# A change to a kernel

A Trainium2 kernel in raw Bass. Each change is traced through the code before it is run; then its result is given, and at the end why.

## The inputs

From the reference program:

~~~python
kernel_name = 'mk_xattn_ffn_d2_seqx_r4_788ec7'
~~~

The reference program's inputs, by name, type and shape:

~~~text
x: float32 [32, 128, 512]
ctx_2048: float32 [32, 128, 512]
L0_xattn_w: float32 [512]
L0_xattn_u: float32 [512]
L0_ffn_Wa: float32 [512, 1536]
L0_ffn_Wp: float32 [512, 512]
L0_ffn_w_std: float32 [16]
L0_ffn_w_rec: float32 [16]
L1_xattn_Wi: float32 [1536, 16]
L1_xattn_bi: float32 [16]
L1_xattn_Wf: float32 [1536, 16]
L1_xattn_bf: float32 [16]
L1_xattn_ln_scale: float32 [512]
L1_ffn_gate_w: float32 [512, 32]
L1_ffn_w_gate: float32 [32, 512, 192]
L1_ffn_w_up: float32 [32, 512, 192]
L1_ffn_w_down: float32 [32, 192, 512]
~~~

## The kernel

This version passes the check below. Parts that the changes do not touch are left out, as marked.

~~~python
from contextlib import ExitStack
import concourse.bass as bass
from concourse import mybir
F32 = mybir.dt.float32
BF16 = mybir.dt.bfloat16
F16 = mybir.dt.float16
U32 = mybir.dt.uint32
ALU = mybir.AluOpType
ACT = mybir.ActivationFunctionType
AX = mybir.AxisListType
P = 128
NEG = -1.0e30
K_SHIFT = 16.0
ROUND = 1.5 * 2.0 ** 23
U_CAP = 70.0
def build(nc, x, ctx_in, w, u, Wa, Wp, w_std, w_rec, Wi, bi, Wf, bf, ln_scale, gate_w, w_gate, w_up,
          w_down, out, NB=None, NE=None):
    B, T, D = x.shape
    H = w_std.shape[0]
    R = 8
    DH = D // H
    DS = DH - R
    KC = D // P
    E = gate_w.shape[1]
    INTER = w_gate.shape[2]
    I2 = INTER - P
    CAP = 2 * (B * T * 8 // E)
    assert T == P and H == 16 and DH == 32 and KC == 4 and E == 32 and INTER == 192
    nb, ne = NB or B, NE or E
    THRESH = 0.1
    QSCALE = float(DH) ** -0.5
    TOK = B * T
    GROUP = 2 * P
    SLOTS = E * CAP
    COLS = SLOTS // P
    WSC = 256.0
    acc_d = nc.dram_tensor("acc_scratch", [TOK + 3 * GROUP, D], F32, kind="Internal").ap()
    z_d = nc.dram_tensor("z_scratch", [TOK + GROUP, D], F32, kind="Internal").ap()
    slot_d = nc.dram_tensor("slot_scratch", [SLOTS + P, 2], U32, kind="Internal").ap()
    with ExitStack() as whole:
        def sem(name):
            return whole.enter_context(nc.semaphore(name))
        def sbw(name, shape, dt=F32):
            return whole.enter_context(nc.sbuf_tensor(name, shape, dt))
        ps = whole.enter_context(nc.psum_tensor("ps", [P, 8, 512], F32))
        counts = sbw("counts", [P, E], U32)
        with ExitStack() as ctx:
            def sb(name, shape, dt=F32):
                return ctx.enter_context(nc.sbuf_tensor(name, shape, dt))
# ... lines 50 to 279 left out
            def _(sp):
# ... lines 281 to 315 left out
                def load_x(i):
                    sp.wait_ge(x_free, 1)
                    sp.sem_inc(x_free, -1)
                    sp.dma_start(xt[:, :], x[bass.ds(i, 1)].rearrange("a p d -> p (a d)")).then_inc(x_loaded, 16)
                def load_ctx(i):
                    sp.wait_ge(ct_free, 1)
                    sp.sem_inc(ct_free, -1)
                    sp.dma_start(ct[:, :], ctx_in[bass.ds(i, 1)].rearrange("a p d -> p (a d)")).then_inc(ctx_loaded, 16)
                def store(i):
                    sp.wait_ge(x3_go, 1)
                    sp.sem_inc(x3_go, -1)
                    sp.dma_start(acc_d[bass.ds(i * P, P), :], x3[:, :]).then_inc(x3_stored, 16)
                load_x(1)
                load_ctx(1)
                load_x(2)
                with sp.Fori(1, nb - 2) as i:
                    load_ctx(i + 1)
                    load_x(i + 2)
# ... lines 334 to 343 left out
            def _(pool):
# ... lines 345 to 402 left out
                def weigh_keys():
                    pool.wait_ge(e_ready, 1)
                    pool.sem_inc(e_ready, -1)
                    pool.tensor_tensor(gg[:, :, :], gam[:, :, :], ex[:, :, :], ALU.mult).then_inc(g_ready, 1)
                    pool.tensor_tensor(cc[:, :, :], zc[:, :, :], ex[:, :, :], ALU.mult).then_inc(c_ready, 1)
# ... lines 408 to 423 left out
                def minus_running_max():
                    pool.wait_ge(m_ready, 1)
                    pool.sem_inc(m_ready, -1)
                    for r in range(4):
                        pool.tensor_tensor(bd[0:H, r, :, :], ind[:, r, :].unsqueeze(2).to_broadcast([H, 4, T]),
                                           ncmx[:, :].unsqueeze(1).to_broadcast([H, 4, T]), ALU.mult).then_inc(bd_ready, 1)
# ... lines 430 to 438 left out
                def store_pairs():
                    pool.wait_ge(pairs_ready, 1)
                    pool.sem_inc(pairs_ready, -1)
                    for k in range(8):
                        pool.indirect_dma_start(out=slot_d[:, :], out_offset=bass.IndirectOffsetOnAxis(ap=slots[:, k:k + 1], axis=0),
                                                in_=pair[:, k, :], in_offset=None).then_inc(pairs_stored, 16)
                pool.wait_ge(tabs_ready, 1)
                pool.sem_inc(tabs_ready, -1)
                def pairs_done(n):
                    pool.wait_ge(pairs_stored, n * (16 * 8))
                    pool.sem_inc(pairs_free, 1)
# ... lines 450 to 466 left out
                weigh_keys()
                step(True, False, None, True)
                step(True, True, None, True)
                with pool.Fori(2, nb - 1) as i:
                    step(True, True, i - 1, True)
                step(True, True, nb - 2, False)
                step(False, True, nb - 1, False)
                store_pairs()
                pairs_done(nb)
# ... lines 476 to 478 left out
            def _(act):
# ... lines 480 to 502 left out
                def exp_k():
                    act.wait_ge(kT_ps, 1)
                    act.sem_inc(kT_ps, -1)
                    act.activation(ex[:, :, :].rearrange("p k t -> p (k t)"), ps[:, 3, :], ACT.Exp,
                                   bias=nshift[:, :]).then_inc(e_ready, 1)
                def vT_copy():
                    act.wait_ge(cT_ps, 1)
                    act.sem_inc(cT_ps, -1)
                    act.activation(vT[:, :, :].rearrange("p k t -> p (k t)"), ps[:, 0, :], ACT.Copy).then_inc(vT_ready, 1)
                def xnT_copy():
                    act.wait_ge(xnT_ps, 1)
                    act.sem_inc(xnT_ps, -1)
                    act.activation(xnT[:, :, :].rearrange("p k t -> p (k t)"), ps[:, 3, :], ACT.Copy).then_inc(xnT_ready, 1)
                def k_copy():
                    act.wait_ge(k_ps, 1)
                    act.sem_inc(k_ps, -1)
                    act.activation(ks[:, :, :].rearrange("p k t -> p (k t)"), ps[:, 1, :], ACT.Copy).then_inc(k_ready, 1)
                def v_copy():
                    act.wait_ge(v_ps, 1)
                    act.sem_inc(v_ps, -1)
                    act.activation(vs[:, :], ps[:, 2, :], ACT.Copy).then_inc(v_ready, 1)
# ... lines 524 to 531 left out
                def pT_copy(r):
                    act.wait_ge(pT_ps_act, 1)
                    act.sem_inc(pT_ps_act, -1)
                    bank = (2, 0, 1, 3)[r]
                    act.activation(pT[:, r, :, :].rearrange("p c t -> p (c t)"), ps[:, bank, :], ACT.Copy)\
                       .then_inc(pT_ready_act, 1)
                def oT_copy():
                    act.wait_ge(oT_ps, 1)
                    act.sem_inc(oT_ps, -1)
                    act.activation(oT[:, :, :].rearrange("p k t -> p (k t)"), ps[:, 0, :], ACT.Copy).then_inc(oT_ready, 1)
                def qT_copy():
                    act.wait_ge(qT_ps, 1)
                    act.sem_inc(qT_ps, -1)
                    act.activation(qT[:, :, :].rearrange("p k t -> p (k t)"), ps[:, 4, :], ACT.Copy).then_inc(qT_ready, 1)
# ... lines 546 to 559 left out
                def efm_part():
                    act.wait_ge(fm_ready, 1)
                    act.sem_inc(fm_ready, -1)
                    act.activation(efm[:, :], fm[:, :], ACT.Exp, scale=-1.0).then_inc(efm_ready, 1)
                def exp_log_d(rs):
                    for r in rs:
                        act.wait_ge(l_ps, 1)
                        act.sem_inc(l_ps, -1)
                        act.activation(dm[:, r, :, :].rearrange("p c t -> p (c t)"), ps[:, (4, 6)[r % 2], :],
                                       ACT.Exp).then_inc(d_ready, 1)
                def squares():
                    act.wait_ge(hc_ready, 1)
                    act.sem_inc(hc_ready, -1)
                    act.activation(hsq[:, :, :], hc[:, :, :], ACT.Square).then_inc(hsq_ready, 1)
# ... lines 574 to 580 left out
                def zT_copy(i):
                    act.wait_ge(zT_ps, 1)
                    act.sem_inc(zT_ps, -1)
                    act.activation(zT[:, :, :].rearrange("p k t -> p (k t)"), ps[:, 6, :], ACT.Copy).then_inc(zT_ready, 1)
                    act.dma_start(z_d[bass.ds(i * P, P), :], zn[:, :]).then_inc(zn_stored, 16)
                def router_exp():
                    act.wait_ge(nmx_ready, 1)
                    act.sem_inc(nmx_ready, -1)
                    act.activation(er[:, :], ps[:, 7, 0:E], ACT.Exp, bias=nmx[:, :]).then_inc(er_ready, 1)
                def x1_copy():
                    act.wait_ge(x1_go, 1)
                    act.sem_inc(x1_go, -1)
                    act.activation(x1[:, :], x1n[:, :], ACT.Copy).then_inc(x1_ready, 1)
# ... lines 594 to 644 left out
                xnT_copy()
                step(True, False, None, True)
                step(True, True, 0, True)
                with act.Fori(2, nb - 1) as i:
                    step(True, True, i - 1, True)
                step(True, True, nb - 2, False)
                step(False, True, nb - 1, False)
            @block.tensor
            def _(pe):
                pe.wait_ge(const_ready, 1)
                pe.sem_inc(const_ready, -1)
                def turn(bank, src, signal):
                    for c in range(4):
                        m = pe.transpose(ps[:, bank, c * P:(c + 1) * P], src(c), ident[:, :])
                    m.then_inc(signal, 1)
                def k_turn():
                    pe.wait_ge(kn_ready, 1)
                    pe.sem_inc(kn_ready, -1)
                    turn(3, lambda c: kn[:, c * P:(c + 1) * P], kT_ps)
                def ctx_turn():
                    pe.wait_ge(ctx_loaded, 16)
                    pe.sem_inc(ctx_loaded, -16)
                    turn(0, lambda c: ct[:, c * P:(c + 1) * P], cT_ps)
                def y_turn():
                    pe.wait_ge(y_ready, 1)
                    pe.sem_inc(y_ready, -1)
                    turn(7, lambda c: yy[:, c, :], yT_ps)
                def xn_turn():
                    pe.wait_ge(xn_ready, 1)
                    pe.sem_inc(xn_ready, -1)
                    turn(3, lambda c: xn[:, c * P:(c + 1) * P], xnT_ps)
# ... lines 676 to 682 left out
                def q():
                    pe.wait_ge(xnT_ready, 1)
                    pe.sem_inc(xnT_ready, -1)
                    head_product(0, q_ps)
                def k():
                    head_product(1, k_ps)
                    pe.wait_ge(q_ready, 1)
                    pe.sem_inc(q_ready, -1)
                def v():
                    for k in range(KC):
                        m = pe.matmul(ps[:, 2, :], xnT[:, k, :], wv[:, k, :], start=(k == 0), stop=(k == KC - 1))
                    m.then_inc(v_ps, 1)
                def scores(r):
                    bank = (3, 0, 1, 3)[r]
                    pe.matmul(ps[:, bank, :], identb[:, :], mask_ts[:, :, :].rearrange("p a t -> p (a t)"),
                              start=True, stop=False, skip_group_check=True)
                    for c in range(4):
                        m = pe.matmul(ps[:, bank, c * T:(c + 1) * T], qs[32 * r:32 * r + 32, c, :],
                                      ks[32 * r:32 * r + 32, c, :], start=False, stop=True, skip_group_check=True)
                    m.then_inc(s_ps, 1)
                def p_turn(r):
                    pe.wait_ge(p_ready, 1)
                    pe.sem_inc(p_ready, -1)
                    bank = (2, 0, 1, 3)[r]
                    turn(bank, lambda c: pr[:, r, c, :], (pT_ps_dve, pT_ps_act)[r % 2])
# ... lines 708 to 716 left out
                def o_turn():
                    pe.wait_ge(on_ready, 1)
                    pe.sem_inc(on_ready, -1)
                    turn(0, lambda c: on[:, c * P:(c + 1) * P], oT_ps)
                def project():
                    pe.wait_ge(oT_ready, 1)
                    pe.sem_inc(oT_ready, -1)
                    for k in range(KC):
                        m = pe.matmul(ps[:, 1, :], oT[:, k, :], wp[:, k, :], start=(k == 0), stop=(k == KC - 1))
                    m.then_inc(att_ps, 1)
                def query_turn():
                    pe.wait_ge(qn_ready, 1)
                    pe.sem_inc(qn_ready, -1)
                    turn(4, lambda c: qn[:, c * P:(c + 1) * P], qT_ps)
                def gates():
# ... lines 732 to 735 left out
                    for j in range(2):
                        for k in range(KC):
                            m = pe.matmul(ps[0:48, 4, 0:T], wg[:, j, k, :], (qT, kT2)[j][:, k, :],
                                          start=(j == 0 and k == 0), stop=(j == 1 and k == KC - 1))
                    m.then_inc(g_ps, 1)
                def qk(r):
                    for c in range(4):
                        m = pe.matmul(ps[:, (5, 7)[r % 2], c * T:(c + 1) * T], kT2[32 * r:32 * r + 32, c, :],
                                      qT[32 * r:32 * r + 32, c, :], start=True, stop=True)
                    m.then_inc(qk_ps, 1)
                def log_d(r):
                    lb = (4, 6)[r % 2]
                    pe.wait_ge(bd_ready, 1)
                    pe.sem_inc(bd_ready, -1)
                    pe.matmul(ps[:, lb, :], identb[:, :], mask_st[:, :, :].rearrange("p a t -> p (a t)"),
                              start=True, stop=False, skip_group_check=True)
                    pe.matmul(ps[:, lb, :], ar[:, :], bd[:, r, :, :].rearrange("h c t -> h (c t)"),
                              start=False, stop=True, skip_group_check=True).then_inc(l_ps, 1)
                def head_sums():
                    pe.wait_ge(efm_ready, 1)
# ... lines 756 to 763 left out
                def z_turn():
                    pe.wait_ge(zn_ready, 1)
                    pe.sem_inc(zn_ready, -1)
                    turn(6, lambda c: zn[:, c * P:(c + 1) * P], zT_ps)
                def router():
                    pe.wait_ge(zT_ready, 1)
                    pe.sem_inc(zT_ready, -1)
                    for k in range(KC):
                        m = pe.matmul(ps[:, 7, 0:E], zT[:, k, :], gw[:, k, :], start=(k == 0), stop=(k == KC - 1))
                    m.then_inc(rl_ps, 1)
                def places():
                    pe.wait_ge(sel_ready, 1)
                    pe.sem_inc(sel_ready, -1)
                    pe.matmul(ps[:, 7, 64:64 + E], ustrict[:, :], selb[:, :], start=True, stop=False)
                    pe.matmul(ps[:, 7, 64:64 + E], onesb[:, :], selacc[:, :], start=False, stop=True).then_inc(pos_ps, 1)
                def step(ab, cd, ahead):
                    if cd:
# ... lines 781 to 844 left out
                q()
                step(True, False, True)
                step(True, True, True)
                with pe.Fori(2, nb - 1):
                    step(True, True, True)
                step(True, True, False)
                step(False, True, False)
                pe.wait_ge(sel_ready, 1)
                pe.sem_inc(sel_ready, -1)
                pe.matmul(ps[:, 7, 0:E], onesb[:, :], selacc[:, :], start=True, stop=True).then_inc(cnt_ps, 1)
            @block.vector
            def _(dve):
# ... lines 857 to 898 left out
                def stats(n, src):
                    dve.bn_stats(st[n][:, :], src).then_inc(dve_step, 1)
                    dve.wait_ge(dve_step, 1)
                    dve.sem_inc(dve_step, -1)
                    dve.bn_aggr(mv[n][:, :], st[n][:, :]).then_inc((st0, st1, st2, st3)[n], 1)
                def norm(n, src, dst, signal):
                    dve.wait_ge((rs0, rs1, rs2, rs3)[n], 1)
                    dve.sem_inc((rs0, rs1, rs2, rs3)[n], -1)
                    dve.tensor_scalar(dst, src, mv[n][:, 0:1], rstd[n][:, 0:1], ALU.subtract, ALU.mult).then_inc(signal, 1)
                def flat(t):
                    return t[:, :, :].rearrange("p k t -> p (k t)")
                def key_stats():
                    dve.wait_ge(x_loaded, 16)
                    dve.sem_inc(x_loaded, -16)
                    stats(0, xt[:, :])
                def key_norm():
                    norm(0, xt[:, :], kn[:, :], kn_ready)
# ... lines 916 to 983 left out
                def wkv_ratio():
                    dve.reciprocal(rden[:, :, :], cc[:, :, :]).then_inc(dve_step, 1)
                    dve.wait_ge(dve_step, 1)
                    dve.sem_inc(dve_step, -1)
                    dve.tensor_tensor(yy[:, :, :], cv[:, :, :], rden[:, :, :], ALU.mult).then_inc(y_ready, 1)
# ... lines 989 to 996 left out
                def q_copy():
                    dve.wait_ge(q_ps, 1)
                    dve.sem_inc(q_ps, -1)
                    dve.tensor_copy(flat(qs), ps[:, 0, :]).then_inc(q_ready, 1)
                def row_max(r):
                    dve.wait_ge(s_ps, 1)
                    dve.sem_inc(s_ps, -1)
                    bank = (3, 0, 1, 3)[r]
                    dve.tensor_reduce(nm[:, r, :], ps[:, bank, :].rearrange("p (c t) -> p c t", c=4), AX.X, ALU.max,
                                      negate=True).then_inc(nm_ready, 1)
                def pT_copy(r):
                    dve.wait_ge(pT_ps_dve, 1)
                    dve.sem_inc(pT_ps_dve, -1)
                    bank = (2, 0, 1, 3)[r]
                    dve.tensor_copy(pT[:, r, :, :].rearrange("p c t -> p (c t)"), ps[:, bank, :]).then_inc(pT_ready_dve, 1)
# ... lines 1012 to 1057 left out
                def wide(t, n):
                    return t[:, :].unsqueeze(2).to_broadcast([P, H, n])
# ... lines 1060 to 1095 left out
                def head_var():
                    dve.wait_ge(hsq_ready, 1)
                    dve.sem_inc(hsq_ready, -1)
                    dve.tensor_reduce(hvar[:, :], hsq[:, :, :], AX.X, ALU.add).then_inc(hvar_ready, 1)
                def head_norm():
                    dve.wait_ge(hrs_ready, 1)
                    dve.sem_inc(hrs_ready, -1)
                    dve.tensor_tensor(hn[:, :, :], hc[:, :, :], wide(hrs, DH), ALU.mult).then_inc(hn_ready, 1)
                def third_stats():
                    dve.wait_ge(x3_ready, 1)
                    dve.sem_inc(x3_ready, -1)
                    dve.sem_inc(x3_go, 1)
                    stats(3, x3[:, :])
                def third_norm():
                    dve.wait_ge(zn_stored, 16)
                    dve.sem_inc(zn_stored, -16)
                    norm(3, x3[:, :], zn[:, :], zn_ready)
                def router_max():
                    dve.wait_ge(rl_ps, 1)
                    dve.sem_inc(rl_ps, -1)
                    dve.tensor_reduce(nmx[:, :], ps[:, 7, 0:E], AX.X, ALU.max, negate=True).then_inc(nmx_ready, 1)
                def choose():
                    dve.wait_ge(er_ready, 1)
                    dve.sem_inc(er_ready, -1)
                    dve.max(top[:, :], er[:, :]).then_inc(dve_step, 1)
                    dve.wait_ge(dve_step, 1)
                    dve.sem_inc(dve_step, -1)
                    dve.match_replace(er2[:, :], top[:, :], er[:, :], -1.0).then_inc(dve_step, 1)
                    dve.wait_ge(dve_step, 1)
                    dve.sem_inc(dve_step, -1)
                    dve.tensor_scalar(sel[:, :], er2[:, :], 0.0, None, ALU.is_lt)
                    dve.tensor_scalar(selb[:, :], er2[:, :], 0.0, None, ALU.is_lt).then_inc(sel_ready, 1)
                def take_places():
                    dve.wait_ge(pos_ps, 1)
                    dve.sem_inc(pos_ps, -1)
                    dve.tensor_copy(pos[:, :], ps[:, 7, 64:64 + E])
                    dve.tensor_tensor(selacc[:, :], selacc[:, :], selb[:, :], ALU.add)
                def make_pairs():
                    dve.tensor_reduce(s8[:, :], top[:, :], AX.X, ALU.add).then_inc(dve_step, 1)
                    dve.wait_ge(dve_step, 1)
                    dve.sem_inc(dve_step, -1)
                    dve.reciprocal(r8[:, :], s8[:, :]).then_inc(dve_step, 1)
                    dve.wait_ge(dve_step, 1)
                    dve.sem_inc(dve_step, -1)
                    dve.tensor_scalar(wsel[:, :], er[:, :], r8[:, :], 1.0 / WSC, ALU.mult, ALU.mult).then_inc(dve_step, 1)
                    dve.wait_ge(dve_step, 1)
                    dve.sem_inc(dve_step, -1)
                    dve.scalar_tensor_tensor(kept[:, :], pos[:, :], float(CAP), sel[:, :], ALU.is_lt, ALU.mult)
                    dve.tensor_scalar(key3[:, :], pos[:, :], 0.5 - P / 2, 1.0 / P, ALU.add, ALU.mult).then_inc(dve_step, 1)
                    dve.wait_ge(dve_step, 1)
                    dve.sem_inc(dve_step, -1)
                    dve.scalar_tensor_tensor(key2[:, :], pos[:, :], float(COLS), slot1[:, :], ALU.mult, ALU.add)
                    dve.tensor_scalar(key3[:, :], key3[:, :], ROUND, None, ALU.add).then_inc(dve_step, 1)
                    dve.wait_ge(dve_step, 1)
                    dve.sem_inc(dve_step, -1)
                    dve.tensor_scalar(key3[:, :], key3[:, :], ROUND, 1.0 - P * COLS, ALU.subtract, ALU.mult).then_inc(dve_step, 1)
                    dve.wait_ge(dve_step, 1)
                    dve.sem_inc(dve_step, -1)
                    dve.tensor_tensor(key[:, :], key2[:, :], key3[:, :], ALU.add).then_inc(dve_step, 1)
                    dve.wait_ge(dve_step, 1)
                    dve.sem_inc(dve_step, -1)
                    dve.tensor_tensor(key2[:, :], key[:, :], kept[:, :], ALU.mult).then_inc(dve_step, 1)
                    dve.wait_ge(dve_step, 1)
                    dve.sem_inc(dve_step, -1)
                    dve.max(keys[:, :], key2[:, :]).then_inc(dve_step, 1)
                    dve.wait_ge(dve_step, 1)
                    dve.sem_inc(dve_step, -1)
                    dve.tensor_scalar(miss[:, :], keys[:, :], 0.0, trash[:, :], ALU.is_equal, ALU.mult).then_inc(dve_step, 1)
                    dve.wait_ge(dve_step, 1)
                    dve.sem_inc(dve_step, -1)
                    dve.wait_ge(pairs_free, 1)
                    dve.sem_inc(pairs_free, -1)
                    dve.scalar_tensor_tensor(slots[:, :], miss[:, :], -1.0, keys[:, :], ALU.add, ALU.add)
                    dve.tensor_copy(pair[:, :, 0], tok_f[:, :].to_broadcast([P, 8]))
                    for k in range(8):
                        a = dve.scalar_tensor_tensor(junk[:, k, :], key2[:, :], keys[:, k:k + 1], wsel[:, :], ALU.is_equal,
                                                     ALU.mult, accum_out=pair[:, k, 1:2].bitcast(F32))
                    a.then_inc(dve_step, 1)
                    dve.wait_ge(dve_step, 1)
                    dve.sem_inc(dve_step, -1)
                    dve.tensor_scalar(tok_f[:, :], tok_f[:, :], float(T), None, ALU.add).then_inc(pairs_ready, 1)
                def step(ab, cd, pairs, ahead):
                    if cd:
                        stats(2, x2[:, :])
                    if pairs:
                        take_places()
                    if cd:
                        norm(2, x2[:, :], qn[:, :], qn_ready)
                    if ab:
                        q_copy()
                    if ahead:
                        key_stats()
                    if pairs:
                        make_pairs()
                    if ahead:
                        key_norm()
                    if cd:
                        gate_sums()
                        decayed_scores((0, 1))
                    if ahead:
                        wkv_terms()
                        wkv_scans()
                    if cd:
                        decayed_scores((2, 3))
                    if ab:
                        row_max(0)
                        row_max(1)
                    if ahead:
                        wkv_ratio()
                    if cd:
                        normalize_heads()
                    if ab:
                        row_max(2)
                    if cd:
                        head_mean()
                    if ab:
                        pT_copy(0)
                        row_max(3)
                    if cd:
                        head_var()
                        head_norm()
                    if ab:
                        pT_copy(2)
                    if ahead:
                        first_residual()
                    if cd:
                        third_stats()
                    if ahead:
                        norm(1, x1n[:, :], xn[:, :], xn_ready)
                    if cd:
                        third_norm()
                    if ab:
                        divide_by_row_sums()
                    if cd:
                        router_max()
                        choose()
                    if ab:
                        add_attention()
                    if ahead:
                        dve.sem_inc(x1_go, 1)
                wkv_terms()
                wkv_scans()
                wkv_ratio()
                first_residual()
                norm(1, x1n[:, :], xn[:, :], xn_ready)
                dve.sem_inc(x1_go, 1)
                step(True, False, False, True)
                step(True, True, False, True)
                with dve.Fori(2, nb - 1):
                    step(True, True, True, True)
                step(True, True, True, False)
                step(False, True, True, False)
                take_places()
                make_pairs()
                dve.sem_inc(sel_ready, 1)
                dve.wait_ge(cnt_ps, 1)
                dve.sem_inc(cnt_ps, -1)
                dve.tensor_scalar(cntf[:, :], ps[:, 7, 0:E], float(CAP), 1.0, ALU.min, ALU.max).then_inc(dve_step, 1)
                dve.wait_ge(dve_step, 1)
                dve.sem_inc(dve_step, -1)
                dve.tensor_copy(counts[:, :], cntf[:, :]).then_inc(dve_step, 1)
                dve.wait_ge(dve_step, 1)
                dve.sem_inc(dve_step, -1)
                dve.wait_ge(zn_stored, 16)
                dve.sem_inc(zn_stored, -16)
                dve.wait_ge(pairs_free, 1)
                dve.sem_inc(pairs_free, -1)
        with ExitStack() as ctx:
            def sb(name, shape, dt=F32):
                return ctx.enter_context(nc.sbuf_tensor(name, shape, dt))
            NGRP = CAP // GROUP
            USUAL = NGRP // 2 + 1
            YBUF = 3
            ident = sb("ident2", [P, P])
            zero_i = sb("zero_i", [P, P])
            wst = sb("wst", [P, KC, 2, INTER])
            wdst = sb("wdst", [P, 2, D])
            wh = sb("wh", [P, 2, KC, 2 * INTER], F16)
            wl = sb("wl", [P, 2, KC, 2 * INTER], F16)
            dh = sb("dh", [P, 2, 2, D], F16)
            dl = sb("dl", [P, 2, 2, D], F16)
            slot_t = sb("slot_t", [P, COLS, 2], U32)
            rows_now = sb("rows_now", [P, 2], U32)
            wts_now = sb("wts_now", [P, 2])
            m_add = sb("m_add", [P, YBUF, 2], U32)
            xg = [sb(f"xg{b}", [P, 2, D]) for b in range(USUAL)]
            xh = sb("xh", [P, KC, GROUP], F16)
            xl = sb("xl", [P, KC, GROUP], F16)
            s1 = sb("s1", [P, GROUP])
            s2 = sb("s2", [I2, GROUP])
            h1 = sb("h1", [P, GROUP])
            h2 = sb("h2", [I2, GROUP])
            hh1 = sb("hh1", [P, GROUP], F16)
            hx2 = sb("hx2", [P, GROUP], F16)
            hl1 = sb("hl1", [P, GROUP], F16)
            y = sb("y", [P, YBUF, 2, D])
            w_loaded = sem("w_loaded")
            w_staged = sem("w_staged")
            hi_ready = sem("hi_ready")
            hi_down_ready = sem("hi_down_ready")
            slots_loaded = sem("slots_loaded")
            wh_ready0 = sem("wh_ready0")
            wh_ready1 = sem("wh_ready1")
            landed = [sem(f"rows_landed{b}") for b in range(USUAL)]
            rows_free = [sem(f"rows_free{b}") for b in range(USUAL)]
            rows_ps_act = sem("rows_ps_act")
            rows_ps_dve = sem("rows_ps_dve")
            xh_low_k = sem("xh_low_k")
            xh_low_k_pe = sem("xh_low_k_pe")
            xh_high_k_pe = sem("xh_high_k_pe")
            xl_ready = sem("xl_ready")
            gate2_ps = sem("gate2_ps")
            gate_ps = sem("gate_ps")
            up_ps = sem("up_ps")
            s2_ready = sem("s2_ready")
            s_ready = sem("s_ready")
            hx2_ready = sem("hx2_ready")
            hh1_ready = sem("hh1_ready")
            hl1_ready = sem("hl1_ready")
            y_ps = sem("y_ps")
            wy_ready = [sem(f"wy_ready{h}") for h in range(2)]
            added = [[sem(f"added{k}_{h}") for h in range(2)] for k in range(YBUF)]
            copied = sem("copied")
            id_ready = sem("id_ready")
            slots_ready = sem("slots_ready")
            all_added = sem("all_added")
            wh_ready = (wh_ready0, wh_ready1)
            block2 = ctx.enter_context(nc.Block())
            PARTS = ((0, 2 * P, 0, P), (2 * P, 2 * INTER, P, INTER))
            def in_parts(t, j, c0, c1):
                return t[:, j, :, c0:c1].rearrange("p k (s n) -> p k s n", s=2)
            def pairs_of_experts(eng, expert):
                with eng.Fori(0, ne // 2 - 1) as i:
                    for j in range(2):
                        expert(2 * i + j, j, True)
                for j in range(2):
                    expert(ne - 2 + j, j, j == 0)
            def count_of(eng, e):
                return eng.value_load(counts[0:1, bass.ds(e, 1)], min_val=1, max_val=CAP)
            def y_buffer(g):
                return YBUF - 1 if g == 0 else g % 2
            def written_out_groups(eng, n, group):
                for g in range(2, USUAL):
                    with eng.If(n > g * GROUP):
                        group(g, g)
                with eng.If(n > USUAL * GROUP):
                    with eng.Fori(USUAL, NGRP) as g:
                        with eng.If(n > g * GROUP):
                            group(g, 1)
            @block2.sync
            def _(sp):
                def load(e):
                    for n, src in enumerate((w_gate, w_up)):
                        sp.dma_start(wst[:, :, n, :], src[bass.ds(e, 1)].rearrange("a (k p) n -> p (a k) n", p=P)).then_inc(w_loaded, 16)
                    v_ = w_down[bass.ds(e, 1)].rearrange("a i d -> (a i) d")
                    sp.dma_start(wdst[:, 0, :], v_[0:P, :]).then_inc(w_loaded, 16)
                    sp.dma_start(wdst[0:I2, 1, :], v_[P:INTER, :]).then_inc(w_loaded, 16)
                sp.dma_start(slot_t[:, :, :], slot_d[0:SLOTS, :].rearrange("(p s) c -> p s c", p=P)).then_inc(slots_loaded, 16)
                load(0)
                with sp.Fori(1, ne) as e:
                    sp.wait_ge(w_staged, 1)
                    sp.sem_inc(w_staged, -1)
                    load(e)
                sp.wait_ge(w_staged, 1)
                sp.sem_inc(w_staged, -1)
                sp.wait_ge(all_added, 1)
                sp.sem_inc(all_added, -1)
                sp.dma_start(out.rearrange("b t d -> (b t) d"), acc_d[0:TOK, :]).then_inc(copied, 16)
                sp.wait_ge(copied, 16)
            @block2.gpsimd
            def _(pool):
                def gather(b, rows):
                    pool.wait_ge(rows_free[b], 1)
                    pool.sem_inc(rows_free[b], -1)
                    for h in range(2):
                        pool.indirect_dma_start(out=xg[b][:, h, :], out_offset=None, in_=z_d[:, :],
                                                in_offset=bass.IndirectOffsetOnAxis(ap=rows(h), axis=0)).then_inc(landed[b], 16)
                n_added = [pool.alloc_register(f"n_scattered{k}") for k in range(YBUF)]
                for k in range(YBUF):
                    pool.reg_mov(n_added[k], 0)
                def scatter(k, h):
                    pool.indirect_dma_start(out=acc_d[:, :], out_offset=bass.IndirectOffsetOnAxis(ap=m_add[:, k, h:h + 1], axis=0),
                                            in_=y[:, k, h, :], in_offset=None, compute_op=ALU.add).then_inc(added[k][h], 16)
                def add_rows(k):
                    pool.reg_add(n_added[k], n_added[k], 16)
                    for h in range(2):
                        pool.wait_ge(wy_ready[h], 1)
                        pool.sem_inc(wy_ready[h], -1)
                        scatter(k, h)
                def first_scatter(k):
                    pool.reg_add(n_added[k], n_added[k], 16)
                    for h in range(2):
                        scatter(k, h)
                def earlier_experts_added():
                    n_ = [pool.snap(n_added[k], min_val=16, max_val=16 * (E * NGRP + 2)) for k in range(YBUF)]
                    for k in range(YBUF):
                        for h in range(2):
                            pool.wait_ge(added[k][h], n_[k])
                def gather_group(e, g, b):
                    col = e * (CAP // P) + 2 * g
                    gather(b, lambda h: slot_t[:, col + h, 0:1])
                def expert(e):
                    gather_group(e, 1, 1)
                    add_rows(y_buffer(0))
                    n = pool.value_load(counts[0:1, e:e + 1], min_val=1, max_val=CAP)
                    with pool.If(n > 2 * GROUP):
                        gather_group(e, 2, 2)
                    if e + 1 < ne:
                        gather_group(e + 1, 0, 0)
                    earlier_experts_added()
                    add_rows(y_buffer(1))
                    for g in range(2, USUAL - 1):
                        with pool.If(n > g * GROUP):
                            with pool.If(n > (g + 1) * GROUP):
                                gather_group(e, g + 1, g + 1)
                            add_rows(y_buffer(g))
                    with pool.If(n > (USUAL - 1) * GROUP):
                        add_rows(y_buffer(USUAL - 1))
                    for g in range(USUAL, NGRP):
                        with pool.If(n > g * GROUP):
                            gather_group(e, g, 1)
                            add_rows(y_buffer(g))
                pool.memset(zero_i[:, :], 0.0)
                for t_ in (hh1, hx2, hl1):
                    pool.memset(t_[:, :], 0.0)
                pool.memset(dh[:, 1, :, :], 0.0)
                pool.memset(dl[:, 1, :, :], 0.0)
                pool.memset(y[:, :, :, :], 0.0)
                pool.memset(wts_now[:, :], 0.0)
                for n, t_ in enumerate((rows_now[:, :], m_add[:, 0, :], m_add[:, 1, :], m_add[:, 2, :])):
                    pool.iota(t_.bitcast(mybir.dt.int32), pattern=[[P, 2]], base=TOK + n % 3 * GROUP, channel_multiplier=1).then_inc(pool_step, 1)
                    pool.wait_ge(pool_step, 1)
                    pool.sem_inc(pool_step, -1)
                pool.affine_select(out=ident[:, :], in_=zero_i[:, :], compare_op=ALU.not_equal, fill=1.0, base=0,
                                   pattern=[[-1, P]], channel_multiplier=1).then_inc(pool_step, 1)
                pool.wait_ge(pool_step, 1)
                pool.sem_inc(pool_step, -1)
                pool.sem_inc(id_ready, 2)
                for b in range(USUAL):
                    pool.sem_inc(rows_free[b], 1)
                first_scatter(y_buffer(0))
                pool.wait_ge(slots_loaded, 16)
                pool.sem_inc(slots_loaded, -16)
                pool.sem_inc(slots_ready, 1)
                gather_group(0, 0, 0)
                first_scatter(1)
                first_scatter(0)
                for e in range(ne):
                    expert(e)
                add_rows(y_buffer(0))
            @block2.tensor
            def _(pe):
                n_landed = [pe.alloc_register(f"n_landed{b}") for b in range(USUAL)]
                for b in range(USUAL):
                    pe.reg_mov(n_landed[b], 0)
                def turn(b):
                    pe.reg_add(n_landed[b], n_landed[b], 32)
                    pe.wait_ge(landed[b], pe.snap(n_landed[b], min_val=32, max_val=32 * E * NGRP))
                    for bank, signal in ((0, rows_ps_act), (1, rows_ps_dve)):
                        for n in range(2):
                            k = 2 * bank + n
                            for h in range(2):
                                c0 = n * GROUP + h * P
                                m = pe.transpose(ps[:, bank, c0:c0 + P], xg[b][:, h, k * P:(k + 1) * P], ident[:, :])
                        m.then_inc(signal, 1)
                def down(j, b=None):
                    pe.wait_ge(hx2_ready, 2)
                    pe.sem_inc(hx2_ready, -2)
                    for h in range(2):
                        o, t = ps[:, 5 + h, :], slice(h * P, h * P + P)
                        m = pe.matmul(o, hx2[:, t], dh[:, j, 1, :], start=True, stop=False)
                        if h == 0 and b is not None:
                            m.then_inc(rows_free[b], 1)
                        pe.matmul(o, hx2[0:I2, t], dl[0:I2, j, 1, :], start=False, stop=False)
                    pe.wait_ge(hh1_ready, 1)
                    pe.sem_inc(hh1_ready, -1)
                    for h in range(2):
                        o, t = ps[:, 5 + h, :], slice(h * P, h * P + P)
                        pe.matmul(o, hh1[:, t], dh[:, j, 0, :], start=False, stop=False)
                        pe.matmul(o, hh1[:, t], dl[:, j, 0, :], start=False, stop=False)
                    pe.wait_ge(hl1_ready, 1)
                    pe.sem_inc(hl1_ready, -1)
                    for h in range(2):
                        o, t = ps[:, 5 + h, :], slice(h * P, h * P + P)
                        pe.matmul(o, hl1[:, t], dh[:, j, 0, :], start=False, stop=True).then_inc(y_ps, 1)
                def gate_up(j):
                    def with_xh(c0, dst):
                        for k in range(KC):
                            pe.matmul(ps[:, dst, 0:GROUP], wh[:, j, k, c0:c0 + P], xh[:, k, :], start=(k == 0), stop=False)
                            pe.matmul(ps[:, dst, 0:GROUP], wl[:, j, k, c0:c0 + P], xh[:, k, :], start=False, stop=False)
                    def with_xl(c0, dst, signal):
                        for k in range(KC):
                            m = pe.matmul(ps[:, dst, 0:GROUP], wh[:, j, k, c0:c0 + P], xl[:, k, :], start=False,
                                          stop=(k == KC - 1))
                        m.then_inc(signal, 1)
                    pe.wait_ge(xh_low_k_pe, 1)
                    pe.sem_inc(xh_low_k_pe, -1)
                    pe.wait_ge(xh_high_k_pe, 1)
                    pe.sem_inc(xh_high_k_pe, -1)
                    with_xh(2 * P, 3)
                    with_xh(0, 2)
                    pe.wait_ge(xl_ready, 1)
                    pe.sem_inc(xl_ready, -1)
                    with_xl(2 * P, 3, gate2_ps)
                    with_xl(0, 2, gate_ps)
                    with_xh(P, 4)
                    with_xl(P, 4, up_ps)
                def expert(e, j, more):
                    turn(0)
                    down(1 - j, 0)
                    pe.wait_ge(wh_ready[j], 1)
                    pe.sem_inc(wh_ready[j], -1)
                    gate_up(j)
                    def group(g, b):
                        turn(b)
                        down(j, b)
                        gate_up(j)
                    group(1, 1)
                    n = count_of(pe, e)
                    written_out_groups(pe, n, group)
                pe.wait_ge(id_ready, 1)
                pe.sem_inc(id_ready, -1)
                pe.sem_inc(hx2_ready, 2)
                pe.sem_inc(hh1_ready, 1)
                pe.sem_inc(hl1_ready, 1)
                pairs_of_experts(pe, expert)
                down(1)
            @block2.scalar
            def _(act):
                n_added = [act.alloc_register(f"n_added{k}") for k in range(YBUF)]
                for k in range(YBUF):
                    act.reg_mov(n_added[k], 0)
                def split_gate_up(j):
                    act.wait_ge(w_loaded, 64)
                    act.sem_inc(w_loaded, -64)
                    for c0, c1, n0, n1 in PARTS:
                        a = act.activation(in_parts(wh, j, c0, c1), wst[:, :, :, n0:n1], ACT.Copy, scale=WSC)
                    a.then_inc(hi_ready, 1)
                def split_down(j):
                    act.activation(dh[:, j, 0, :], wdst[:, 0, :], ACT.Copy, scale=WSC)
                    act.activation(dh[I2:2 * I2, j, 1, :], wdst[0:I2, 1, :], ACT.Copy, scale=WSC)
                    act.activation(dh[0:I2, j, 1, :], wdst[0:I2, 1, :], ACT.Copy, scale=WSC).then_inc(hi_down_ready, 1)
                def all_scattered(k):
                    act.reg_add(n_added[k], n_added[k], 16)
                    n_ = act.snap(n_added[k], min_val=16, max_val=16 * (E * NGRP + 2))
                    for h in range(2):
                        act.wait_ge(added[k][h], n_)
                def weigh(k):
                    all_scattered(k)
                    act.activation(m_add[:, k, :], rows_now[:, :], ACT.Copy)
                    for h in range(2):
                        act.wait_ge(y_ps, 1)
                        act.sem_inc(y_ps, -1)
                        act.activation(y[:, k, h, :], ps[:, 5 + h, :], ACT.Copy, scale=wts_now[:, h:h + 1])\
                           .then_inc((wy_ready[0], act_step)[h], 1)
                    act.wait_ge(act_step, 1)
                    act.sem_inc(act_step, -1)
                    act.sem_inc(wy_ready[1], 1)
                def note(col):
                    act.activation(rows_now[:, :], slot_t[:, bass.ds(col, 2), 0], ACT.Copy)
                    act.activation(wts_now[:, :], slot_t[:, bass.ds(col, 2), 1].bitcast(F32), ACT.Copy).then_inc(act_step, 1)
                    act.wait_ge(act_step, 1)
                    act.sem_inc(act_step, -1)
                def group(col, k, split=None):
                    act.wait_ge(rows_ps_act, 1)
                    act.sem_inc(rows_ps_act, -1)
                    act.activation(xh[:, 0:2, :], ps[:, 0, :].rearrange("p (k t) -> p k t", k=2), ACT.Copy).then_inc(xh_low_k, 1)
                    if split is not None:
                        split()
                    weigh(k)
                    note(col)
                    act.wait_ge(gate2_ps, 1)
                    act.sem_inc(gate2_ps, -1)
                    act.activation(s2[:, :], ps[0:I2, 3, 0:GROUP], ACT.Silu, scale=1.0 / WSC).then_inc(s2_ready, 1)
                    act.wait_ge(gate_ps, 1)
                    act.sem_inc(gate_ps, -1)
                    act.activation(s1[:, :], ps[:, 2, 0:GROUP], ACT.Silu, scale=1.0 / WSC).then_inc(s_ready, 1)
                def expert(e, j, more):
                    c0 = e * (CAP // P)
                    group(c0, y_buffer(0), (lambda: split_gate_up(1 - j)) if more else None)
                    group(c0 + 2, y_buffer(1), (lambda: split_down(1 - j)) if more else None)
                    n = count_of(act, e)
                    with act.Fori(1, NGRP // 2) as two:
                        for g in range(2):
                            with act.If(n > two * (2 * GROUP) + g * GROUP):
                                group(c0 + two * 4 + 2 * g, y_buffer(2 + g))
                act.preload_act_table_set("silu_and_others")
                split_gate_up(0)
                split_down(0)
                act.wait_ge(id_ready, 1)
                act.sem_inc(id_ready, -1)
                act.wait_ge(slots_ready, 1)
                act.sem_inc(slots_ready, -1)
                pairs_of_experts(act, expert)
                weigh(y_buffer(0))
                for k in range(YBUF):
                    all_scattered(k)
                act.sem_inc(all_added, 1)
            @block2.vector
            def _(dve):
                def split_low(j):
                    dve.wait_ge(hi_ready, 1)
                    dve.sem_inc(hi_ready, -1)
                    for c0, c1, n0, n1 in PARTS:
                        dve.scalar_tensor_tensor(in_parts(wl, j, c0, c1), wst[:, :, :, n0:n1], WSC, in_parts(wh, j, c0, c1),
                                                 ALU.mult, ALU.subtract)
                def split_low_down(j):
                    dve.wait_ge(hi_down_ready, 1)
                    dve.sem_inc(hi_down_ready, -1)
                    dve.scalar_tensor_tensor(dl[:, j, 0, :], wdst[:, 0, :], WSC, dh[:, j, 0, :], ALU.mult, ALU.subtract)
                    dve.scalar_tensor_tensor(dl[0:I2, j, 1, :], wdst[0:I2, 1, :], WSC, dh[0:I2, j, 1, :],
                                             ALU.mult, ALU.subtract).then_inc(dve_step, 1)
                    dve.wait_ge(dve_step, 1)
                    dve.sem_inc(dve_step, -1)
                    dve.sem_inc(wh_ready[j], 1)
                    dve.sem_inc(w_staged, 1)
                def gated(up, s, hi, hi_signal, full, low, low_signal):
                    dve.scalar_tensor_tensor(hi, up, 1.0 / WSC, s, ALU.mult, ALU.mult).then_inc(hi_signal, 1)
                    dve.scalar_tensor_tensor(full, up, 1.0 / WSC, s, ALU.mult, ALU.mult).then_inc(dve_step, 1)
                    dve.wait_ge(dve_step, 1)
                    dve.sem_inc(dve_step, -1)
                    dve.tensor_tensor(low, full, hi, ALU.subtract).then_inc(low_signal, 1)
                def group(split=None):
                    dve.wait_ge(rows_ps_dve, 1)
                    dve.sem_inc(rows_ps_dve, -1)
                    dve.tensor_copy(xh[:, 2:4, :], ps[:, 1, :].rearrange("p (k t) -> p k t", k=2)).then_inc(xh_high_k_pe, 1)
                    dve.wait_ge(xh_low_k, 1)
                    dve.sem_inc(xh_low_k, -1)
                    dve.sem_inc(xh_low_k_pe, 1)
                    dve.tensor_tensor(xl[:, 0:2, :], ps[:, 0, :].rearrange("p (k t) -> p k t", k=2), xh[:, 0:2, :],
                                      ALU.subtract).then_inc(dve_step, 1)
                    dve.wait_ge(dve_step, 1)
                    dve.sem_inc(dve_step, -1)
                    dve.tensor_tensor(xl[:, 2:4, :], ps[:, 1, :].rearrange("p (k t) -> p k t", k=2), xh[:, 2:4, :],
                                      ALU.subtract).then_inc(xl_ready, 1)
                    if split is not None:
                        split()
                    dve.wait_ge(s2_ready, 1)
                    dve.sem_inc(s2_ready, -1)
                    gated(ps[I2:2 * I2, 3, 0:GROUP], s2[:, :], hx2[0:I2, :], hx2_ready, h2[:, :], hx2[I2:2 * I2, :], hx2_ready)
                    dve.wait_ge(s_ready, 1)
                    dve.sem_inc(s_ready, -1)
                    dve.wait_ge(up_ps, 1)
                    dve.sem_inc(up_ps, -1)
                    gated(ps[:, 4, 0:GROUP], s1[:, :], hh1[:, :], hh1_ready, h1[:, :], hl1[:, :], hl1_ready)
                def expert(e, j, more):
                    group((lambda: split_low(1 - j)) if more else None)
                    group((lambda: split_low_down(1 - j)) if more else None)
                    n = count_of(dve, e)
                    written_out_groups(dve, n, lambda g, b: group())
                split_low(0)
                split_low_down(0)
                pairs_of_experts(dve, expert)
_INS = ['x', 'ctx_2048', 'L0_xattn_w', 'L0_xattn_u', 'L0_ffn_Wa', 'L0_ffn_Wp', 'L0_ffn_w_std', 'L0_ffn_w_rec',
        'L1_xattn_Wi', 'L1_xattn_bi', 'L1_xattn_Wf', 'L1_xattn_bf', 'L1_xattn_ln_scale', 'L1_ffn_gate_w',
        'L1_ffn_w_gate', 'L1_ffn_w_up', 'L1_ffn_w_down']
def kernel(**inputs):
    import numpy as _np
    import concourse.bacc as _bacc
    from concourse import mybir as _mybir
    from concourse.bass_utils import run_bass_kernel_spmd as _run
    nc = _bacc.Bacc("TRN2", target_bir_lowering=False, num_devices=1)
    arrays, args = {}, []
    for name in _INS:
        a = _np.ascontiguousarray(inputs[name])
        arrays[f"in_{name}_dram"] = a
        args.append(nc.dram_tensor(f"in_{name}_dram", a.shape, _mybir.dt.from_np(a.dtype), kind="ExternalInput").ap())
    out = nc.dram_tensor("out_0_dram", (32, 128, 512), _mybir.dt.float32, kind="ExternalOutput").ap()
# ... lines 1664 to 1667 left out
~~~

## The check

Each version is built for the chip and then run in the instruction-level simulator with its race detector on. The run must end, and the outputs must be finite and agree with the reference within bounds. A version can fail by a data race, a semaphore race, a deadlock, NaN or inf, wrong values, a read of memory that it has not written, or a refusal by the build. The simulator fills memory that was never written with NaN and refuses most reads of bytes that still belong to an earlier tile.

## Change 1, to the kernel above

~~~diff
--- before.py
+++ after.py
@@ -1291,6 +1291,8 @@
             y = sb("y", [P, YBUF, 2, D])
             w_loaded = sem("w_loaded")
             w_staged = sem("w_staged")
+            up_go = sem("up_go")
+            down_go = sem("down_go")
             hi_ready = sem("hi_ready")
             hi_down_ready = sem("hi_down_ready")
             slots_loaded = sem("slots_loaded")
@@ -1341,18 +1343,27 @@
                 with eng.If(n > USUAL * GROUP):
                     with eng.Fori(USUAL, NGRP) as g:
                         with eng.If(n > g * GROUP):
-                            group(g, 1)
+                            group(g, 2)
             @block2.sync
             def _(sp):
-                def load(e):
+                def load(e, paced=True):
                     for n, src in enumerate((w_gate, w_up)):
+                        if n and paced:
+                            sp.wait_ge(up_go, 1)
+                            sp.sem_inc(up_go, -1)
                         sp.dma_start(wst[:, :, n, :], src[bass.ds(e, 1)].rearrange("a (k p) n -> p (a k) n", p=P)).then_inc(w_loaded, 16)
+                    if paced:
+                        sp.wait_ge(down_go, 1)
+                        sp.sem_inc(down_go, -1)
                     v_ = w_down[bass.ds(e, 1)].rearrange("a i d -> (a i) d")
                     sp.dma_start(wdst[:, 0, :], v_[0:P, :]).then_inc(w_loaded, 16)
                     sp.dma_start(wdst[0:I2, 1, :], v_[P:INTER, :]).then_inc(w_loaded, 16)
                 sp.dma_start(slot_t[:, :, :], slot_d[0:SLOTS, :].rearrange("(p s) c -> p s c", p=P)).then_inc(slots_loaded, 16)
-                load(0)
-                with sp.Fori(1, ne) as e:
+                load(0, paced=False)
+                sp.wait_ge(w_staged, 1)
+                sp.sem_inc(w_staged, -1)
+                load(1, paced=False)
+                with sp.Fori(2, ne) as e:
                     sp.wait_ge(w_staged, 1)
                     sp.sem_inc(w_staged, -1)
                     load(e)
@@ -1395,25 +1406,30 @@
                     col = e * (CAP // P) + 2 * g
                     gather(b, lambda h: slot_t[:, col + h, 0:1])
                 def expert(e):
-                    gather_group(e, 1, 1)
-                    add_rows(y_buffer(0))
                     n = pool.value_load(counts[0:1, e:e + 1], min_val=1, max_val=CAP)
                     with pool.If(n > 2 * GROUP):
                         gather_group(e, 2, 2)
+                    add_rows(y_buffer(0))
+                    with pool.If(n > 3 * GROUP):
+                        gather_group(e, 3, 3)
+                    earlier_experts_added()
+                    add_rows(y_buffer(1))
+                    pool.sem_inc(up_go, 1)
                     if e + 1 < ne:
                         gather_group(e + 1, 0, 0)
-                    earlier_experts_added()
-                    add_rows(y_buffer(1))
-                    for g in range(2, USUAL - 1):
+                    with pool.If(n > 2 * GROUP):
+                        with pool.If(n > 4 * GROUP):
+                            gather_group(e, 4, 4)
+                        add_rows(y_buffer(2))
+                    pool.sem_inc(down_go, 1)
+                    if e + 1 < ne:
+                        gather_group(e + 1, 1, 1)
+                    for g in range(3, USUAL):
                         with pool.If(n > g * GROUP):
-                            with pool.If(n > (g + 1) * GROUP):
-                                gather_group(e, g + 1, g + 1)
                             add_rows(y_buffer(g))
-                    with pool.If(n > (USUAL - 1) * GROUP):
-                        add_rows(y_buffer(USUAL - 1))
                     for g in range(USUAL, NGRP):
                         with pool.If(n > g * GROUP):
-                            gather_group(e, g, 1)
+                            gather_group(e, g, 2)
                             add_rows(y_buffer(g))
                 pool.memset(zero_i[:, :], 0.0)
                 for t_ in (hh1, hx2, hl1):
@@ -1438,6 +1454,7 @@
                 pool.sem_inc(slots_loaded, -16)
                 pool.sem_inc(slots_ready, 1)
                 gather_group(0, 0, 0)
+                gather_group(0, 1, 1)
                 first_scatter(1)
                 first_scatter(0)
                 for e in range(ne):
~~~

### Trace

1. Hunks in order.
 a. Two new semaphores, `up_go` and `down_go`.
 b. `written_out_groups`: groups from `USUAL` up now pass buffer 2 instead of 1 (PE's `turn`/`down`; DVE ignores `b`).
 c. SP `load`: waits on `up_go` before the w_up DMA and on `down_go` before the w_down DMAs. Loads 0 and 1 are unpaced, and the loop runs over 2..ne-1.
 d. Pool `expert`: the count load and the gathers of groups 0 to 4 move, both `go` increments are added, the next expert's group 1 is gathered early, and groups from 5 up use `xg[2]`.
 e. Pool prologue: `gather_group(0, 1, 1)` is added.

2. Numbers. `CAP` = 2·(32·128·8/32) = 2048, `GROUP` = 256, `NGRP` = 8, `USUAL` = 5. Each expert has 16 columns of `slot_t`, two per group. `y_buffer` gives groups 0..7 the values 2, 1, 0, 1, 0, 1, 0, 1.

3. Do Pool and PE agree on which buffer each group uses? PE: `turn(0)`, then `group(1, 1)`, `group(g, g)` for 2..4, and `group(g, 2)` for 5..7. Pool: (e,0)→0, (e,1)→1, 2→2, 3→3, 4→4, and `gather_group(e, g, 2)` for 5..7. The guards match: 2 at n>512, 3 at n>768, 4 at n>1024 (nested inside n>512), and from 5 up at n>g·256. Every gather adds 32 to `landed[b]`, and every `turn(b)` raises its register by 32. For n = 2048, buffer 2 gets four gathers and four turns per expert; for n = 500, none and none. They agree. The largest `landed[2]` is 32·4·32 = 4096, under the snap bound of 8192.

4. Can a gather overwrite rows still being read? Each gather takes one `rows_free[b]`. PE gives it back on the first matmul of `down(..., b)`, after the transposes of `xg[b]`; the Trainium skill states that matmuls complete in program order.
 - Prologue: `rows_free[1]` is 1 before `gather_group(0, 1, 1)`, and `slots_loaded` has been waited for before it.
 - Expert 0, n = 2048: group 1 of expert 1 is gathered after group 2's add; PE released buffer 1 in group 1's `down(j, 1)`.
 - Group 5 into `xg[2]` takes the release of group 2, 6 takes that of 5, and 7 takes that of 6.
 - Expert 1's group 2 takes the release of group 7.
 Only one token per buffer exists at a time, so `landed[b]` never has two gather pairs mixed. Both overwriting and mixed counts are excluded.

5. Can Pool block on something that needs its own later work? The weigh in group g outputs the previous group's result, and it needs `turn(b)` of group g. So the gather of g must precede the add of g.
 - The add for group 0 needs the (e,0) gather, issued in the previous expert.
 - The add for group 1 needs (e,1), also issued in the previous expert or the prologue.
 - Add 2 needs gather 2, at the top of the expert; add 3 needs gather 3, before `earlier_experts_added`; add 4 needs gather 4, before add 2.
 - Adds 5..7 directly follow their own gathers.
 The `rows_free` waits: gather 2 at the top of expert e needs PE's last buffer-2 `down` of e-1. If that was group 7, Pool's group-7 add already waited for its `y_ps`. Likewise 3 and 4. (e+1,0) is released by group 0's `down(1 - j, 0)`, and (e+1,1) by group 1's down, whose result `add_rows(y_buffer(1))` already waited for. No cycle here.

6. Can paced loads form a cycle? `load(e)` for e≥2 first takes `w_staged` for weights e-1, given by DVE in group 1 of expert e-2. It then takes `up_go` number e-2, given by Pool after `add_rows(y_buffer(1))` of expert e-2, and `down_go` number e-2, after the optional group 2.
 - e=2: Pool's expert 0 needs weigh in groups 0, 1 and perhaps 2. ACT's `split_gate_up(1)` needs load 1, unpaced. `load(2)` is needed only in expert 1's group 0.
 - e=17: same with expert 15 supplying and expert 16 consuming.
 - e=31: tokens number 29; the load is consumed in expert 30's group 0. Expert 31 has `more` false.
 `w_staged` gets 32 increments: one after load 0, 30 in the loop, one after it. Counts close.

7. Can two `up_go` increments meet one wait? Expert 1's increment follows `wy_ready` from ACT's group 1. That follows ACT's `w_loaded` ≥ 64 in expert 1's group 0. Those 64 include the w_down DMAs of load 2, issued after SP took both tokens of expert 0. So each decrement precedes the next increment, for `down_go` also. Numbers 30 and 31 are never taken: two units are left over on each. Number 30 is ordered after SP's last `go` wait through load 31, so the surplus satisfies nothing. `added` and `landed` also end nonzero, so a leftover value is not itself a fault here.

8. Does `w_loaded` stay clean? The gate DMA of load e starts after `w_staged`. DVE signals that after `hi_down_ready`, which follows ACT's subtraction of 64 and the reads of `wst` and `wdst`. DVE's `split_low` precedes `split_low_down` and completes in queue order before its `dve_step` wait. Load 1 outside the loop has the same wait in front. Ordered.

9. Do accumulating scatters of different experts overlap? `add_rows(y_buffer(0))` in expert e writes the last group of e-1. `earlier_experts_added()` then waits for all six `added` counts, still directly before `add_rows(y_buffer(1))`, the first scatter of expert e's own rows. The gathers now in between read `z_d` only. The scatter sequence 2, 1, 0, 1, 0… and the count increments per buffer are unchanged, so ACT's `all_scattered(k)` waits match. The Trainium skill's warning about accumulates on the same bytes is met by this wait.

10. Do the moved reads have their data? `counts` is written in the first block and nothing in block 2 writes it; `n` is loaded before its first use. `slot_t` is loaded before any gather. Column for (31,1) is 31·16+2 = 498, within 512; `if e + 1 < ne` stops expert 32. All operands keep their old forms, and SBUF does not grow. The semaphore total cannot be formed from the printed lines; the growth is two.

11. Weighing. The riskiest new access is the gather of groups 5..7 into `xg[2]`, with the next expert's group 2 behind it. It closes with `m.then_inc(rows_free[b], 1)` paired with `group(g, 2)` on PE. The pacing tokens close through ACT's `w_loaded` wait. No fault was found; more gathers in flight on the Pool queue remain a small uncertainty. The forecast is a pass.

Verdict before the run: it passes the check (chance of passing: 90 in 100).

### Result

The version passed the check. It also gave the right result on a Trainium2 chip.

## Why change 1 passed

A near version deadlocked:

~~~text
DeadlockException: Deadlock detected!
simulate(): machine quiescent with 5 timeline(s) still parked — deadlock:
  Core 0: SP waits for PL, PL waits for ACT, ACT waits for SP.
  The program has branches, so an instruction said to be still to come may never run.
  Core 0: SP is stuck at I-3147 (EventSemaphore, just before kernel.py:1354): up_go (Sem200) is 0 and must be >= 1. PL I-3308 (EventSemaphore, just before kernel.py:1379) would add 1, but comes 24 instructions after I-3264, where PL is stuck; 31 more instructions would add to it.
[cut]
~~~

From that version to this one:

~~~diff
--- before.py
+++ after.py
@@ -1361,5 +1361,8 @@
                 sp.dma_start(slot_t[:, :, :], slot_d[0:SLOTS, :].rearrange("(p s) c -> p s c", p=P)).then_inc(slots_loaded, 16)
                 load(0, paced=False)
-                with sp.Fori(1, ne) as e:
+                sp.wait_ge(w_staged, 1)
+                sp.sem_inc(w_staged, -1)
+                load(1, paced=False)
+                with sp.Fori(2, ne) as e:
                     sp.wait_ge(w_staged, 1)
                     sp.sem_inc(w_staged, -1)
~~~

The easiest place to break is the new pacing of weight loads. ACT's group 0 of expert 0 runs `split_gate_up(1 - j)` before `weigh(k)`, and that split waits `act.wait_ge(w_loaded, 64)` for load 1. Pool's first `up_go` increment stands after `add_rows(y_buffer(1))`, which needs ACT's weigh in group 1. Load 1 must therefore need no token. `load(1, paced=False)` gives that, and `sp.Fori(2, ne)` makes load e take the token of expert e-2, while its weights are first wanted in group 0 of expert e-1.

The near version kept `sp.Fori(1, ne)`, so load 1 was paced. Its message shows `up_go` at 0, Pool stuck 24 instructions before the increment, and the cycle SP, Pool, ACT, SP. The printed part does not name ACT's semaphore; it is likely `w_loaded`, where load 1's gate DMA brings only 16 of 64. The message counts one coming increment and 31 more, which matches 32 experts. The rule, from the code and borne out by the message, is that a producer may not wait for a token whose giver needs data that the producer issues only behind that wait. The chip run also gave the right result.

The trace in hindsight. The forecast was right. Step 6 decided it: load 1 is unpaced, and load 2 takes expert 0's tokens but is needed only in expert 1's group 0. Step 7's recount holds: 32 increments on each of `up_go` and `down_go`, 30 taken, two left. Step 6's 32 on `w_staged` also holds: one initial split and 31 experts with `more` true, against 1 + 30 + 1 waits. Step 11 ranked reuse of `xg[2]` as riskiest; the near run shows the exemption of load 1 was at least as delicate, and step 6 had closed it. The result settles the doubts over the semaphore total in step 10 and over more gathers in flight in step 11. No step rested on left-out lines.

To carry over. When loads are paced by tokens from a later stage, run the first trips by hand and check that each load's token is given by work that does not itself wait for that load.
